# A change to a kernel

A Trainium2 kernel in raw Bass. Each change is traced through the code before it is run; then its result is given, and at the end why.

## The inputs

The reference program's inputs, by name, type and shape:

~~~text
L0_attn_X: float32 [2, 1024, 128]
L0_attn_Wq: float32 [128, 128]
L0_attn_Wv: float32 [128, 128]
L0_attn_q_norm_w: float32 [16, 8]
L0_attn_v_norm_w: float32 [16, 8]
L0_ffn_Wqkv: float32 [6, 128, 3072]
L0_ffn_q_scale: float32 [6, 64]
L0_ffn_k_scale: float32 [6, 64]
L0_ffn_Wo: float32 [6, 1024, 128]
L0_ffn_ln_g: float32 [6, 128]
L0_ffn_ln_b: float32 [6, 128]
L0_ffn_W1: float32 [6, 128, 682]
L0_ffn_b1: float32 [6, 682]
L0_ffn_W2: float32 [6, 341, 128]
L0_ffn_b2: float32 [6, 128]
~~~

## The kernel

This version passes the check below. Parts that the changes do not touch are left out, as marked.

~~~python
from contextlib import ExitStack
import concourse.bass as bass
from concourse import mybir
ALU = mybir.AluOpType
ACT = mybir.ActivationFunctionType
AX = mybir.AxisListType
F32 = mybir.dt.float32
I32 = mybir.dt.int32
P = 128
LAYERS = 6
# ... lines 11 to 16 stand in the diff
FT = INNER // P
WIN = 32
NW = P // WIN
FF = 341
FFT = [(0, 128), (128, 128), (256, FF - 256)]
LH, LD = 16, 8
LG = 4
LGH = LH // LG
# ... lines 25 to 31 left out
def bcast(ap, axis, count):
    wide = ap.unsqueeze(axis)
    shape = list(wide.shape)
    shape[axis] = count
    return wide.broadcast_to(shape)
def build(nc, x_in, wqv_in, lin_w_in, wqkv_in, scales_in, wo_in, w1_in, b1_in, w2_in, cols_in,
          square_in, head_in, head_cols_in, window_in, rope_in, out):
    with ExitStack() as ctx:
        def sb(name, shape, stack=ctx):
            return stack.enter_context(nc.sbuf_tensor(name, shape, F32))
        def sem(name, stack=ctx):
            return stack.enter_context(nc.semaphore(name))
        x1 = sb("x1", [P, NB, P])
        xT = sb("xT", [P, NB * P])
        square = sb("square", [P, 4, P])
        eps = sb("eps", [P, 2])
        ident, mean_w, causal, head_blocks = (square[:, k, :] for k in range(4))
        weights = Weights(nc, ctx, wqkv_in, scales_in, wo_in, w1_in, b1_in, w2_in, cols_in, window_in, rope_in)
        linear_attention(nc, ctx, x_in, wqv_in, lin_w_in, square_in, head_in, head_cols_in, weights,
                         x1, xT, square, eps)
        layers(nc, ctx, weights, xT, ident, mean_w, eps)
        last_norm(nc, ctx, x1, xT, ident, eps, out)
class Weights:
    def __init__(self, nc, ctx, wqkv_in, scales_in, wo_in, w1_in, b1_in, w2_in, cols_in, window_in, rope_in):
        def sb(name, shape):
            return ctx.enter_context(nc.sbuf_tensor(name, shape, F32))
        def sem(name):
            return ctx.enter_context(nc.semaphore(name))
# ... lines 60 to 68 left out
        self.tables_loaded, self.wqkv_loaded, self.wo_loaded, self.w1_loaded, self.w2_loaded = (
            sem("tables_loaded"), sem("wqkv_loaded"), sem("wo_loaded"), sem("w1_loaded"), sem("w2_loaded"))
# ... lines 71 to 73 left out
    def load_tables(self, sp):
# ... lines 75 to 78 left out
        for t, (at, rows) in enumerate(FFT):
            sp.dma_start(self.b1[0:rows, t, :], self.b1_in[at:at + rows, :]).then_inc(self.tables_loaded, 16)
# ... lines 81 to 89 left out
    def load_w2(self, sp, layer):
        for t, (at, rows) in enumerate(FFT):
            sp.dma_start(self.w2[0:rows, t, :], self.w2_in[bass.ds(layer, 1), at:at + rows, :]
                         .rearrange("a p n -> p (a n)")).then_inc(self.w2_loaded, 16)
class Norm:
    def __init__(self, nc, ctx, tag, eps):
        self.eps = eps
        def sb(name, shape):
            return ctx.enter_context(nc.sbuf_tensor(f"{tag}_{name}", shape, F32))
        def sem(name):
            return ctx.enter_context(nc.semaphore(f"{tag}_{name}"))
        self.sq, self.mean, self.var = sb("sq", [P, NB, P]), sb("mean", [P, NB]), sb("var", [P, NB])
        self.std, self.rstd = sb("std", [P, NB]), sb("rstd", [P, NB])
# ... lines 103 to 130 stand in the diff
            return ctx.enter_context(nc.sbuf_tensor(name, shape, F32))
        def sem(name):
            return ctx.enter_context(nc.semaphore(name))
        x = sb("x", [P, NB, P])
        wqv = sb("wqv", [P, 2 * P])
        lin_w = sb("lin_w", [P, 2 * P])
        head_of = sb("head_of", [P, LH])
        head_cols = sb("head_cols", [P, LGH, P // LG])
# ... lines 139 to 148 stand in the diff
        v_tok = sb("v_tok", [P, 2, P])
        k_feat = sb("k_feat", [P, 2, P])
        q_feat = sb("q_feat", [P, 2, P])
        q_heads = sb("q_heads", [P, 2, LH, P])
        v_heads = sb("v_heads", [P, 2, LG, LGH, P // LG])
        scores = sb("scores_lin", [P, 2, LH, P])
        state = sb("state", [P, P])
        delta = sb("delta", [P, P])
        oT = sb("oT", [P, P])
        ps = ctx.enter_context(nc.psum_tensor("ps_lin", [P, 4096], F32))
# ... lines 159 to 165 stand in the diff
            sem("qv_rooted"), sem("qv_inverted"), sem("qv_scaled"), sem("qv_weighted"))
        qsT_done, qsT_copied = sem("qsT_done"), sem("qsT_copied")
        q_staged, k_staged, v_staged = sem("q_staged"), sem("k_staged"), sem("v_staged")
        heads_cut, v_cut = sem("heads_cut"), sem("v_cut")
        scored, causal_cut = sem("scored"), sem("causal_cut")
        out_done, oT_copied, out_turned = sem("out_done"), sem("oT_copied"), sem("out_turned")
        out_copied, state_done = sem("out_copied"), sem("state_done")
        delta_cut, state_kept = sem("delta_cut"), sem("state_kept")
# ... lines 174 to 179 stand in the diff
            for n in range(2):
                step(n, n)
            with eng.Fori(1, NB // 2 - 1) as j:
                step(2 * j, 0)
                step(2 * j + 1, 1)
            for n in range(NB - 2, NB):
# ... lines 186 to 192 stand in the diff
            sp.dma_start(wqv[:, :], wqv_in).then_inc(w_loaded, 16)
            sp.dma_start(lin_w[:, :], lin_w_in.partition_broadcast(P)).then_inc(w_loaded, 16)
            weights.load_tables(sp)
            weights.load_wqkv(sp, 0)
            weights.load_wo(sp, 0)
            weights.load_w1(sp, 0)
            weights.load_w2(sp, 0)
# ... lines 200 to 222 stand in the diff
                for g in range(LG):
                    if not (isinstance(n, int) and n == 0):
                        pe.wait_ge(causal_cut, LG * (n - 1) + g + 1)
                    pe.matmul(psa[:, g * 512:(g + 1) * 512], k_feat[:, u, :],
                              q_heads[:, u, LGH * g:LGH * (g + 1), :], start=True, stop=True).then_inc(scored, 1)
            def turn_back(n):
                pe.wait_ge(oT_copied, n + 1)
                if not (isinstance(n, int) and n == 0):
                    pe.wait_ge(out_copied, n)
                pe.transpose(ps_turn, oT[:, :], ident).then_inc(out_turned, 1)
            def outputs(n, u):
# ... lines 234 to 238 left out
                pe.matmul(ps_out, state[:, :], qT[:, bass.ds(n * P, P)], start=True, stop=False,
                          skip_group_check=True)
                for h in range(LGH):
                    for g in range(LG):
                        rows = slice(g * (P // LG), (g + 1) * (P // LG))
                        last = pe.matmul(ps_out[rows, :], v_heads[:, u, g, h, :], scores[:, u, LGH * g + h, :],
                                         start=False, stop=(h == LGH - 1), skip_group_check=True)
                last.then_inc(out_done, 1)
# ... lines 247 to 251 left out
                if has_block(n + 1):
                    score(n + 1, 1 - u)
                if has_block(n - 1):
                    turn_back(n - 1)
                outputs(n, u)
# ... lines 257 to 281 stand in the diff
                act.activation(k_feat[:, u, :], xnT[:, bass.ds(n * P, P)], ACT.Copy).then_inc(k_staged, 1)
            def stage_v(n, u):
                act.activation(k_tok[:, u, :], xn[:, bass.ds(n, 1), :].rearrange("p a d -> p (a d)"), ACT.Copy)
                act.activation(v_tok[:, u, :], qv[:, bass.ds(n, 1), P:2 * P].rearrange("p a d -> p (a d)"),
                               ACT.Copy).then_inc(v_staged, 1)
            def copy_back(n):
                act.wait_ge(out_turned, n + 1)
                act.activation(o[:, bass.ds(n, 1), :].rearrange("p a d -> p (a d)"), ps_turn, ACT.Copy)\
                   .then_inc(out_copied, 1)
            def step(n, u):
# ... lines 292 to 295 left out
                    stage_k(n + 2, u)
                if has_block(n - 1):
                    copy_back(n - 1)
                act.wait_ge(out_done, n + 1)
                act.activation(oT[:, :], ps_out, ACT.Copy).then_inc(oT_copied, 1)
# ... lines 301 to 333 stand in the diff
                    dve.wait_ge(scored, LG * n + g + 1)
                    if not (isinstance(n, int) and n < 2):
                        dve.wait_ge(out_done, n - 1)
                    dve.tensor_tensor(scores[:, u, LGH * g:LGH * (g + 1), :],
                                      psa[:, g * 512:(g + 1) * 512].rearrange("p (h q) -> p h q", h=LGH),
                                      bcast(causal, 1, LGH), ALU.mult).then_inc(causal_cut, 1)
            cut_scores(0, 0)
            for b in range(BATCH):
                base = b * BPB
                dve.memset(state[:, :], 0.0).then_inc(state_kept, 1)
                def step(n, u):
# ... lines 345 to 347 left out
                    dve.tensor_tensor(delta[:, :], ps_state, head_blocks, ALU.mult).then_inc(delta_cut, 1)
                    if not (isinstance(n, int) and (n + 1) % BPB == 0):
                        dve.wait_ge(delta_cut, n + 1)
                        dve.wait_ge(state_kept, n + 1)
                        dve.tensor_tensor(state[:, :], state[:, :], delta[:, :], ALU.add)\
                           .then_inc(state_kept, 1)
                for n in range(2):
                    step(base + n, n)
                with dve.Fori(base // 2 + 1, (base + BPB) // 2 - 1) as j:
                    step(2 * j, 0)
# ... lines 358 to 378 stand in the diff
                                   ALU.mult).then_inc(heads_cut, 1)
            def cut_values(n, u):
                pool.wait_ge(v_staged, n + 1)
                pool.tensor_tensor(v_heads[:, u, :, :, :],
                                   bcast(v_tok[:, u, :].rearrange("p (g j) -> p g j", g=LG), 2, LGH),
                                   bcast(head_cols[:, :, :], 1, LG), ALU.mult).then_inc(v_cut, 1)
            def step(n, u):
                if has_block(n + 2):
                    pool.wait_ge(scored, LG * (n + 1))
                    cut_heads(n + 2, u)
                if has_block(n + 1):
                    if has_block(n - 1):
                        pool.wait_ge(out_done, n)
                    cut_values(n + 1, 1 - u)
            pool.wait_ge(c_loaded, 48)
            cut_heads(0, 0)
# ... lines 395 to 400 stand in the diff
            return ctx.enter_context(nc.sbuf_tensor(name, shape, F32))
        def sem(name):
            return ctx.enter_context(nc.semaphore(name))
        def psum(name):
            return ctx.enter_context(nc.psum_tensor(name, [P, 1024], F32))
# ... lines 406 to 419 left out
        qT = sb("qT", [P, FT, P])
# ... lines 421 to 440 left out
        names = (
# ... lines 442 to 447 left out
            "masked maxed summed inverted normed residual1 shifted2 carried2 centered hatted "
# ... lines 449 to 451 left out
        S = {name: sem(name) for name in names}
        S.update(tables_loaded=weights.tables_loaded, wqkv_loaded=weights.wqkv_loaded,
                 wo_loaded=weights.wo_loaded, w1_loaded=weights.w1_loaded, w2_loaded=weights.w2_loaded)
        block = ctx.enter_context(nc.Block())
# ... lines 456 to 468 left out
        def slot(n):
            return xT[:, bass.ds((n % NB) * P, P)]
        @block.sync
        def _(sp):
            def spread_v(n, u):
                turn = n + 1 if isinstance(n, int) else sp.snap(n + 1)
                sp.wait_ge(S["v_copied"], turn)
                sp.wait_ge(S["vwin_free"], turn)
                for s in range(2):
                    at = 2 * WIN * s
                    sp.dma_start(vwin[at:at + WIN, 0, s, :, :], vtok[P - WIN:P, 1 - u, s, :, :])\
                      .then_inc(S["v_spread"], 16)
                    sp.dma_start(vwin[at + WIN:at + 2 * WIN, 0, s, :, :], vtok[0:WIN, u, s, :, :])\
                      .then_inc(S["v_spread"], 16)
                    for w in range(1, NW):
                        sp.dma_start(vwin[at:at + 2 * WIN, w, s, :, :],
                                     vtok[WIN * (w - 1):WIN * (w + 1), u, s, :, :]).then_inc(S["v_spread"], 16)
            sp.wait_ge(S["cleared_pool"], 1)
            for n in range(4):
                spread_v(n, n % 2)
            with sp.Fori(0, LAYERS - 1) as layer:
                sp.wait_ge(S["v_proj"], 2 * NB * layer + 2)
                weights.load_wqkv(sp, layer + 1)
                with sp.Fori(2, NB // 2) as j:
                    spread_v(layer * NB + 2 * j, 0)
                    spread_v(layer * NB + 2 * j + 1, 1)
                used = sp.snap(NB * (layer + 1))
                spread_v(used, 0)
                sp.wait_ge(S["wo_done"], used)
                weights.load_wo(sp, layer + 1)
                spread_v(used + 1, 1)
                spread_v(used + 2, 0)
                sp.wait_ge(S["up_done"], used)
                weights.load_w1(sp, layer + 1)
                spread_v(used + 3, 1)
                sp.wait_ge(S["down_done"], used)
                weights.load_w2(sp, layer + 1)
            with sp.Fori((STEPS - NB) // 2 + 2, STEPS // 2) as j:
                spread_v(2 * j, 0)
                spread_v(2 * j + 1, 1)
        @block.tensor
        def _(pe):
            def project(n, u, k, dst, done):
                pe.wait_ge(S["staged1"], n + 1)
                pe.wait_ge(S["wqkv_loaded"], 16 * (n // NB + 1))
                for c in range(2):
                    w = wqkv[:, bass.ds((n // NB) % 2, 1), k * INNER + c * 512:k * INNER + (c + 1) * 512]
                    pe.matmul(dst[:, c * 512:(c + 1) * 512], xs1[:, u, 0:P], w.rearrange("p a n -> p (a n)"),
                              start=True, stop=True).then_inc(S[done], 1)
            def transpose_all(dst, src, done):
                for f in range(FT):
                    last = pe.transpose(dst[:, f * P:(f + 1) * P], src[:, f * P:(f + 1) * P], ident)
                last.then_inc(S[done], 1)
            def score(n, u, dst):
# ... lines 523 to 526 left out
                for f in range(FT):
                    for w in range(NW):
                        rows = slice(WIN * w, WIN * (w + 1))
                        last = pe.matmul(dst[rows, f * P:(f + 1) * P], qT[:, f, rows],
                                         kT[:, u, f, :, WIN * w:WIN * (w + 2)], start=True, stop=True)
                last.then_inc(S["scores_done"], 1)
            def attend(n, dst):
                pe.wait_ge(S["pT_copied"], n + 1)
                pe.wait_ge(S["v_spread"], SPREADS * (n + 1))
                for f in range(FT):
                    for w in range(NW):
                        rows = slice(WIN * w, WIN * (w + 1))
                        last = pe.matmul(dst[rows, f * P:(f + 1) * P], pT[:, f, rows], vwin[:, w, :, f, :],
                                         start=True, stop=True)
                last.then_inc(S["vwin_free"], 1)
            def out_project(n):
                pe.wait_ge(S["attnT_copied"], n + 1)
                pe.wait_ge(S["wo_loaded"], 16 * (n // NB + 1))
                for f in range(FT):
                    last = pe.matmul(pm[:, 512:512 + P], wo[:, f, :], attnT[:, f, :], start=(f == 0),
                                     stop=(f == FT - 1))
                last.then_inc(S["wo_done"], 1)
# ... lines 549 to 563 left out
            def ff_up(n, dst):
                pe.wait_ge(S["xn2_ready"], n + 1)
                pe.wait_ge(S["w1_loaded"], 16 * (n // NB + 1))
                for half in range(2):
                    for t, (at, rows) in enumerate(FFT):
                        last = pe.matmul(dst[0:rows, 512 * half + t * P:512 * half + (t + 1) * P],
                                         w1[:, half * FF + at:half * FF + at + rows], xn2[:, :],
                                         start=True, stop=True)
                last.then_inc(S["up_done"], 1)
            def ff_down(n):
# ... lines 574 to 577 left out
                for t, (at, rows) in enumerate(FFT):
                    last = pe.matmul(pm[:, 0:P], w2[0:rows, t, :], hid[0:rows, t, :], start=(t == 0),
                                     stop=(t == 2))
                last.then_inc(S["down_done"], 1)
# ... lines 582 to 642 left out
        def _(act):
            def stage(n, u):
# ... lines 645 to 652 left out
                act.activation(carry1[64:P, bass.ds(n % BPB + 1, 1)],
                               xT[64:P, bass.ds((n % NB) * P + P - 1, 1)], ACT.Copy).then_inc(S["carried1"], 1)
            def copy_k(n, u, src):
# ... lines 656 to 658 left out
                src = src[:, :].rearrange("p (f t) -> p f t", f=FT)
                for s in range(2):
                    rows = slice(64 * s, 64 * s + 64)
                    last = act.activation(kT[rows, u, :, s, WIN:WIN + P], src[rows, :, :], ACT.Copy)
                last.then_inc(S["kT_copied"], 1)
            def carry_k(n, u):
                act.wait_ge(S["kT_copied"], n + 1)
                for s in range(2):
                    rows = slice(64 * s, 64 * s + 64)
                    last = act.activation(kT[rows, 1 - u, :, s, 0:WIN], kT[rows, u, :, s, P:P + WIN], ACT.Copy)
                last.then_inc(S["k_carried"], 1)
            def square(n, k, src, proj, summed, done):
                if not (isinstance(n, int) and n == 0):
                    act.wait_ge(S[summed], n)
                for c in range(2):
                    act.wait_ge(S[proj], 2 * n + c + 1)
                    last = act.activation(squares[:, k, c * 512:(c + 1) * 512], src[:, c * 512:(c + 1) * 512],
                                          ACT.Square)
                last.then_inc(S[done], 1)
            def copy_v(n, u, src):
# ... lines 679 to 682 left out
                for c in range(2):
                    act.wait_ge(S["v_proj"], 2 * n + c + 1)
                    last = act.activation(vtok[:, u, :, 4 * c:4 * c + 4, :].rearrange("p s f d -> p f s d"),
                                          src[:, c * 512:(c + 1) * 512]
                                          .rearrange("p (f s d) -> p f s d", f=FT // 2, s=2), ACT.Copy)
                last.then_inc(S["v_copied"], 1)
# ... lines 689 to 692 left out
            def copy_out(src, dst, waits, done, n):
                act.wait_ge(S[waits], n + 1)
                act.activation(dst[:, :, :].rearrange("p f t -> p (f t)"), src[:, :], ACT.Copy)\
                   .then_inc(S[done], 1)
            def ff_square(n):
                act.wait_ge(S["centered"], n + 1)
                act.activation(xcsq[:, :], xc[:, :], ACT.Square).then_inc(S["xc_squared"], 1)
            def ff_gelu(n, src):
                act.wait_ge(S["up_done"], n + 1)
                for t, (at, rows) in enumerate(FFT):
                    last = act.activation(gate[0:rows, t, :], src[0:rows, 512 + t * P:512 + (t + 1) * P],
                                          ACT.Gelu, bias=b1[0:rows, t, bass.ds(2 * (n // NB) + 1, 1)])
                last.then_inc(S["gelued"], 1)
            def step(n, u):
                a, b, c = slots(u)
                if runs(n):
                    if not (isinstance(n, int) and n == 0):
                        act.wait_ge(S["warmed_exp"], n)
                    act.activation(warm_exp[:, :], eps[:, 0:1], ACT.Exp).then_inc(S["warmed_exp"], 1)
# ... lines 712 to 729 left out
                if runs(n - 2):
                    if not (isinstance(n, int) and n == 2):
                        act.wait_ge(S["warmed"], n - 2)
                    act.activation(warm[:, :], eps[:, 0:1], ACT.Gelu).then_inc(S["warmed"], 1)
# ... lines 734 to 741 left out
        def _(dve):
            def tables(n, u):
                dve.tensor_tensor(table[:, u, :, :].rearrange("p k d -> p (k d)"),
                                  rope[:, bass.ds(n % BPB, 1), :, :].rearrange("p a k d -> p (a k d)"),
                                  scales[:, bass.ds(n // NB, 1), :, :].rearrange("p a k d -> p (a k d)"),
                                  ALU.mult).then_inc(S["tabled"], 1)
            def turn(n, u, k, src, squared, turned, added):
                dve.wait_ge(S[squared], n + 1)
                if not (isinstance(n, int) and n == 0):
                    dve.wait_ge(S[added], n)
                cos = table[:, u, 2 * k, :]
                v = src[:, :].rearrange("p (h a d) -> p h a d", h=HEADS, a=2)
                dve.tensor_tensor(rot[:, u, k, :, :, :].rearrange("p h a d -> p h (a d)"),
                                  src[:, :].rearrange("p (h d) -> p h d", h=HEADS),
                                  bcast(cos, 1, HEADS), ALU.mult).then_inc(S[turned], 1)
                for a in range(2):
                    sin = table[:, u, 2 * k + 1, 32 * a:32 * a + 32]
                    dve.tensor_tensor(rot_sin[:, k, :, a, :], v[:, :, 1 - a, :], bcast(sin, 1, HEADS),
                                      ALU.mult).then_inc(S[turned], 1)
            def norm_square(n, k, folded, summed):
                dve.wait_ge(S[folded], n + 1)
                dve.tensor_reduce(ss[:, k, :], squares[:, k, :].rearrange("p (h a d) -> p h a d", h=HEADS, a=2)
                                  [:, :, 0, :], AX.X, ALU.add).then_inc(S[summed], 1)
            def find_roots(n):
# ... lines 766 to 781 left out
                dve.tensor_scalar(root[:, :].bitcast(I32), minus_half[:, :].bitcast(I32), -0.5, GUESS,
                                  ALU.mult, ALU.add).then_inc(S["refined"], 1)
                for i in range(NEWTON):
# ... lines 785 to 791 left out
                    dve.scalar_tensor_tensor(out=root[:, :], in0=root_t[:, :], scalar=1.5, in1=root[:, :],
                                             op0=ALU.add, op1=ALU.mult).then_inc(S["refined"], 1)
            def mask(n, u, src):
# ... lines 795 to 797 left out
                dve.tensor_tensor(sm[:, :, :], src[:, :].rearrange("p (h k) -> p h k", h=HEADS),
                                  bcast(m, 1, HEADS), ALU.add).then_inc(S["masked"], 1)
                dve.wait_ge(S["masked"], n + 1)
                dve.tensor_reduce(rowmax[:, :], sm[:, :, :], AX.X, ALU.max).then_inc(S["maxed"], 1)
            def sums(n):
                dve.wait_ge(S["exped"], n + 1)
                dve.tensor_reduce(rowsum[:, :], probs[:, :, :], AX.X, ALU.add).then_inc(S["summed"], 1)
                dve.wait_ge(S["summed"], n + 1)
                dve.reciprocal(rinv[:, :], rowsum[:, :]).then_inc(S["inverted"], 1)
            def normalise(n, src):
                dve.wait_ge(S["vwin_free"], n + 2)
                dve.wait_ge(S["inverted"], n + 1)
                dve.tensor_tensor(attn[:, :, :], src[:, :].rearrange("p (h d) -> p h d", h=HEADS),
                                  bcast(rinv[:, :], 2, DH), ALU.mult).then_inc(S["normed"], 1)
            def residual1(n):
                dve.wait_ge(S["wo_done"], n + 1)
                y, x = pm[:, 512:512 + P], slot(n)
                dve.tensor_tensor(xs2[0:64, 0:P], y[0:64, :], x[0:64, :], ALU.add)
                dve.tensor_tensor(xs2[64:P, 1:P + 1], y[64:P, :], x[64:P, :], ALU.add).then_inc(S["shifted2"], 1)
# ... lines 817 to 820 left out
                dve.tensor_tensor(x, y, x, ALU.add).then_inc(S["residual1"], 1)
                dve.tensor_copy(carry2[64:P, bass.ds(n % BPB + 1, 1)], xs2[64:P, P:P + 1])\
                   .then_inc(S["carried2"], 1)
            def center(n):
                dve.wait_ge(S["mean_done"], n + 1)
                dve.tensor_tensor(xc[:, :], xs2[:, 0:P], pm[:, 512:512 + P], ALU.subtract)\
                   .then_inc(S["centered"], 1)
            def ff_norm(n):
                dve.wait_ge(S["rstd_spread"], n + 1)
                dve.tensor_tensor(xhat[:, :], xc[:, :], pm[:, 0:P], ALU.mult).then_inc(S["hatted"], 1)
                dve.wait_ge(S["hatted"], n + 1)
                layer = n // NB
                dve.tensor_scalar(xn2[:, :], xhat[:, :], cols[:, 0, bass.ds(layer, 1)],
                                  cols[:, 1, bass.ds(layer, 1)], ALU.mult, ALU.add)\
                   .then_inc(S["xn2_ready"], 1)
            def ff_gate(n, src):
                dve.wait_ge(S["gelued"], n + 1)
                for t, (at, rows) in enumerate(FFT):
                    dve.scalar_tensor_tensor(out=hid[0:rows, t, :], in0=src[0:rows, t * P:(t + 1) * P],
                                             scalar=b1[0:rows, t, bass.ds(2 * (n // NB), 1)],
                                             in1=gate[0:rows, t, :], op0=ALU.add, op1=ALU.mult)\
                       .then_inc(S["gated"], 1)
            def residual2(n):
                dve.wait_ge(S["down_done"], n + 1)
                dve.wait_ge(S["residual1"], n + 1)
                dve.scalar_tensor_tensor(out=slot(n), in0=pm[:, 0:P], scalar=cols[:, 2, bass.ds(n // NB, 1)],
                                         in1=slot(n), op0=ALU.add, op1=ALU.add).then_inc(S["x_ready"], 1)
            def step(n, u):
# ... lines 849 to 869 left out
                if runs(n - 1):
                    center(n - 1)
# ... lines 872 to 883 left out
        @block.gpsimd
        def _(pool):
            pool.memset(vtok[:, :, :, :, :], 0.0).then_inc(S["cleared_pool"], 1)
            pool.memset(kT[:, :, :, :, :], 0.0).then_inc(S["cleared_pool"], 1)
            pool.memset(vwin[:, :, :, :, :], 0.0).then_inc(S["vwin_free"], 1)
            def add(n, u, k, turned, added):
                pool.wait_ge(S[turned], 3 * (n + 1))
                r = rot[:, u, k, :, :, :].rearrange("p h a d -> p h (a d)")
                pool.tensor_tensor(r, r, rot_sin[:, k, :, :, :].rearrange("p h a d -> p h (a d)"), ALU.add)\
                    .then_inc(S[added], 1)
            def fold(n, k, squared, folded):
                pool.wait_ge(S[squared], n + 1)
                halves = squares[:, k, :].rearrange("p (h a d) -> p h a d", h=HEADS, a=2)
                pool.tensor_tensor(halves[:, :, 0, :], halves[:, :, 0, :], halves[:, :, 1, :], ALU.add)\
                    .then_inc(S[folded], 1)
            def scale(n, u, k, added, scaled):
                pool.wait_ge(S[added], n + 1)
                pool.wait_ge(S["refined"], ROOT_OPS * (n + 1))
                r = rot[:, u, k, :, :, :].rearrange("p h a d -> p h (a d)")
                pool.tensor_tensor(r, r, bcast(root[:, k * HEADS:(k + 1) * HEADS], 2, DH), ALU.mult).then_inc(S[scaled], 1)
            def take_max(n):
                pool.wait_ge(S["maxed"], n + 1)
                pool.tensor_tensor(sm[:, :, :], sm[:, :, :], bcast(rowmax[:, :], 2, 2 * WIN), ALU.subtract)\
                    .then_inc(S["max_taken"], 1)
            def step(n, u):
                if runs(n + 1):
                    scale(n + 1, 1 - u, 1, "k_added", "k_scaled")
                if runs(n):
                    take_max(n)
                if runs(n + 1):
                    scale(n + 1, 1 - u, 0, "q_added", "q_scaled")
                if runs(n + 2):
                    fold(n + 2, 1, "k_squared", "k_folded")
                    fold(n + 2, 0, "q_squared", "q_folded")
                    add(n + 2, u, 1, "k_turned", "k_added")
                    add(n + 2, u, 0, "q_turned", "q_added")
            run(pool, step)
def last_norm(nc, outer, x1, xT, ident, eps, out):
    with ExitStack() as ctx:
        y = ctx.enter_context(nc.sbuf_tensor("y", [P, NB, P], F32))
        ps = ctx.enter_context(nc.psum_tensor("ps_last", [P, NB * P], F32))
        turned = ctx.enter_context(nc.semaphore("turned"))
        added = ctx.enter_context(nc.semaphore("added"))
# ... lines 927 to 951 stand in the diff
    causal = (i[:, None] <= i[None, :]).astype(float)
    blocks = (i[:, None] // LD == i[None, :] // LD).astype(float)
    square = np.stack([eye, np.full((P, P), 1.0 / P), causal, blocks], 1).astype(np.float32)
    head = (i[:, None] // LD == np.arange(LH)[None, :]).astype(np.float32)
    cols = (np.arange(P // LG)[None, :] // LD == np.arange(LGH)[:, None]).reshape(-1).astype(np.float32)
# ... lines 957 to 967 left out
    scale = base[None, :] ** power[:, None]
    cos, sin = np.cos(freqs), np.sin(freqs)
    both = lambda a, b: np.concatenate([a, b], -1)
    parts = [both(cos * scale, cos * scale), both(-sin * scale, sin * scale),
             both(cos / scale, cos / scale), both(-sin / scale, sin / scale)]
    rope = np.stack(parts, 1).reshape(BPB, P, 4, DH).transpose(1, 0, 2, 3).astype(np.float32)
    return square, head, cols, window, np.ascontiguousarray(rope)
def kernel(L0_attn_X, L0_attn_Wq, L0_attn_Wv, L0_attn_q_norm_w, L0_attn_v_norm_w, L0_ffn_Wqkv,
# ... lines 976 to 983 left out
    laid = {
        "x": a(L0_attn_X).reshape(BATCH * SEQ, P),
        "wqv": np.concatenate([a(L0_attn_Wq).T, a(L0_attn_Wv).T], 1),
        "lin_w": np.concatenate([a(L0_attn_q_norm_w).reshape(-1), a(L0_attn_v_norm_w).reshape(-1)]),
# ... lines 988 to 1004 left out
~~~

## The check

Each version is built for the chip and then run in the instruction-level simulator with its race detector on. The run must end, and the outputs must be finite and agree with the reference within bounds. A version can fail by a data race, a semaphore race, a deadlock, NaN or inf, wrong values, a read of memory that it has not written, or a refusal by the build. The simulator fills memory that was never written with NaN and refuses most reads of bytes that still belong to an earlier tile.

## Change 1, to the kernel above

~~~diff
--- before.py
+++ after.py
@@ -11,6 +11,8 @@
 BATCH, SEQ = 2, 1024
 BPB = SEQ // P
 NB = BATCH * BPB
+PARTS = 4
+PB = NB // PARTS
 STEPS = LAYERS * NB
 HEADS, DH = 16, 64
 INNER = HEADS * DH
@@ -103,28 +105,47 @@
         self.summed, self.meaned, self.centered = sem("summed"), sem("meaned"), sem("centered")
         self.squared, self.varsum, self.rooted = sem("squared"), sem("varsum"), sem("rooted")
         self.inverted, self.done = sem("inverted"), sem("done")
-    def vector(self, dve, k, src, dst):
-        dve.tensor_reduce(self.mean[:, :], src, AX.X, ALU.add).then_inc(self.summed, 1)
-        dve.wait_ge(self.summed, k)
-        dve.tensor_scalar(self.mean[:, :], self.mean[:, :], 1.0 / P, None, ALU.mult).then_inc(self.meaned, 1)
-        dve.wait_ge(self.meaned, k)
-        dve.tensor_tensor(dst, src, bcast(self.mean[:, :], 2, P), ALU.subtract).then_inc(self.centered, 1)
-        dve.wait_ge(self.squared, k)
-        dve.tensor_reduce(self.var[:, :], self.sq[:, :, :], AX.X, ALU.add).then_inc(self.varsum, 1)
-        dve.wait_ge(self.rooted, k)
-        dve.reciprocal(self.rstd[:, :], self.std[:, :]).then_inc(self.inverted, 1)
-        dve.wait_ge(self.inverted, k)
-        dve.tensor_tensor(dst, dst, bcast(self.rstd[:, :], 2, P), ALU.mult).then_inc(self.done, 1)
-    def scalar(self, act, k, dst):
-        act.wait_ge(self.centered, k)
-        act.activation(self.sq[:, :, :], dst, ACT.Square).then_inc(self.squared, 1)
-        act.wait_ge(self.varsum, k)
-        act.activation(self.std[:, :], self.var[:, :], ACT.Sqrt, scale=1.0 / P, bias=self.eps)\
-           .then_inc(self.rooted, 1)
+    def vector(self, dve, k, src, dst, ready):
+        def center(q):
+            at, mean = PARTS * k + q + 1, self.mean[:, q * PB:(q + 1) * PB]
+            ready(q)
+            dve.tensor_reduce(mean, src(q), AX.X, ALU.add).then_inc(self.summed, 1)
+            dve.wait_ge(self.summed, at)
+            dve.tensor_scalar(mean, mean, 1.0 / P, None, ALU.mult).then_inc(self.meaned, 1)
+            dve.wait_ge(self.meaned, at)
+            dve.tensor_tensor(dst(q), src(q), bcast(mean, 2, P), ALU.subtract).then_inc(self.centered, 1)
+        def sum_squares(q):
+            dve.wait_ge(self.squared, PARTS * k + q + 1)
+            dve.tensor_reduce(self.var[:, q * PB:(q + 1) * PB], self.sq[:, q * PB:(q + 1) * PB, :], AX.X, ALU.add)\
+               .then_inc(self.varsum, 1)
+        def scale(q):
+            at, rstd = PARTS * k + q + 1, self.rstd[:, q * PB:(q + 1) * PB]
+            dve.wait_ge(self.rooted, at)
+            dve.reciprocal(rstd, self.std[:, q * PB:(q + 1) * PB]).then_inc(self.inverted, 1)
+            dve.wait_ge(self.inverted, at)
+            dve.tensor_tensor(dst(q), dst(q), bcast(rstd, 2, P), ALU.mult).then_inc(self.done, 1)
+        for i in range(PARTS + 2):
+            if i < PARTS:
+                center(i)
+            if 0 <= i - 1 < PARTS:
+                sum_squares(i - 1)
+            if i >= 2:
+                scale(i - 2)
+    def scalar(self, act, k, dst, rooted=None):
+        for i in range(PARTS + 1):
+            if i < PARTS:
+                act.wait_ge(self.centered, PARTS * k + i + 1)
+                act.activation(self.sq[:, i * PB:(i + 1) * PB, :], dst(i), ACT.Square).then_inc(self.squared, 1)
+            if i >= 1:
+                part = slice((i - 1) * PB, i * PB)
+                act.wait_ge(self.varsum, PARTS * k + i)
+                act.activation(self.std[:, part], self.var[:, part], ACT.Sqrt, scale=1.0 / P, bias=self.eps)\
+                   .then_inc(self.rooted, 1)
+                if rooted:
+                    rooted(i - 1)
 def linear_attention(nc, outer, x_in, wqv_in, lin_w_in, square_in, head_in, head_cols_in, weights,
                      x1, xT, square, eps):
     ident, _, causal, head_blocks = (square[:, k, :] for k in range(4))
-    HALF = NB // 2
     NH2 = 2 * LH
     with ExitStack() as ctx:
         def sb(name, shape):
@@ -139,10 +160,10 @@
         xn = sb("xn", [P, NB, P])
         xnT = sb("xnT", [P, NB * P])
         qv = sb("qv", [P, NB, 2 * P])
-        qvsq = sb("qvsq", [P, HALF, 2 * P])
-        qvss = sb("qvss", [P, HALF * NH2])
-        qvstd = sb("qvstd", [P, HALF * NH2])
-        qvr = sb("qvr", [P, HALF * NH2])
+        qvsq = sb("qvsq", [P, 2, PB, 2 * P])
+        qvss = sb("qvss", [P, 2, PB * NH2])
+        qvstd = sb("qvstd", [P, 2, PB * NH2])
+        qvr = sb("qvr", [P, 2, PB * NH2])
         qT = sb("qT_lin", [P, NB * P])
         o = sb("o", [P, NB, P])
         k_tok = sb("k_tok", [P, 2, P])
@@ -159,7 +180,8 @@
         psa = ps[:, 0:2048]
         psb = ps[:, 2048:4096]
         ps_out, ps_state, ps_turn = ps[:, 2048:2048 + P], ps[:, 2560:2560 + P], ps[:, 3072:3072 + P]
-        x_loaded, w_loaded, c_loaded = sem("x_loaded"), sem("w_loaded"), sem("c_loaded")
+        x_loaded = [sem(f"x{q}_loaded") for q in range(PARTS)]
+        w_loaded, c_loaded = sem("w_loaded"), sem("c_loaded")
         keysT_done, keysT_copied = sem("keysT_done"), sem("keysT_copied")
         qv_done, qv_squared, qv_summed = sem("qv_done"), sem("qv_squared"), sem("qv_summed")
         qv_rooted, qv_inverted, qv_scaled, qv_weighted = (
@@ -174,6 +196,12 @@
         x1_summed, xT_done, eps_set = sem("x1_summed"), sem("xT_done"), sem("eps_set")
         norm = Norm(nc, ctx, "ln", eps[:, 0:1])
         block = ctx.enter_context(nc.Block())
+        def part(tile):
+            return lambda q: tile[:, q * PB:(q + 1) * PB, :]
+        def bank(q):
+            return slice(q * PB * P, (q + 1) * PB * P)
+        def qv_place(q):
+            return psb[:, (q % 2) * PB * 2 * P:(q % 2 + 1) * PB * 2 * P]
         def has_block(n):
             return not isinstance(n, int) or 0 <= n < NB
         def run(eng, step):
@@ -186,7 +214,9 @@
                 step(n, n % 2)
         @block.sync
         def _(sp):
-            sp.dma_start(x[:, :, :], x_in.rearrange("(n p) d -> p n d", p=P)).then_inc(x_loaded, 16)
+            for q in range(PARTS):
+                sp.dma_start(part(x)(q), x_in[q * PB * P:(q + 1) * PB * P, :].rearrange("(n p) d -> p n d", p=P))\
+                  .then_inc(x_loaded[q], 16)
             sp.dma_start(square[:, :, :], square_in).then_inc(c_loaded, 16)
             sp.dma_start(head_of[:, :], head_in).then_inc(c_loaded, 16)
             sp.dma_start(head_cols[:, :, :], head_cols_in.rearrange("(h j) -> h j", h=LGH).partition_broadcast(P)).then_inc(c_loaded, 16)
@@ -200,23 +230,32 @@
         @block.tensor
         def _(pe):
             pe.wait_ge(c_loaded, 48)
-            pe.wait_ge(norm.done, 1)
-            for n in range(NB):
-                last = pe.transpose(psa[:, n * P:(n + 1) * P], xn[:, n, :], ident)
-            last.then_inc(keysT_done, 1)
-            pe.wait_ge(w_loaded, 32)
-            pe.wait_ge(keysT_copied, 1)
-            for g, dst in enumerate((psb, psa)):
-                for n in range(HALF):
-                    last = pe.matmul(dst[:, n * 2 * P:(n + 1) * 2 * P],
-                                     xnT[:, (g * HALF + n) * P:(g * HALF + n + 1) * P], wqv[:, :],
+            def turn_keys(q):
+                pe.wait_ge(norm.done, q + 1)
+                for n in range(q * PB, (q + 1) * PB):
+                    last = pe.transpose(psa[:, n * P:(n + 1) * P], xn[:, n, :], ident)
+                last.then_inc(keysT_done, 1)
+            def project(q):
+                if q >= 2:
+                    pe.wait_ge(qv_scaled, q - 1)
+                pe.wait_ge(keysT_copied, q + 1)
+                for n in range(PB):
+                    last = pe.matmul(qv_place(q)[:, n * 2 * P:(n + 1) * 2 * P],
+                                     xnT[:, (q * PB + n) * P:(q * PB + n + 1) * P], wqv[:, :],
                                      start=True, stop=True)
                 last.then_inc(qv_done, 1)
-            pe.wait_ge(qv_weighted, 2)
-            for n in range(NB):
-                last = pe.transpose(psa[:, n * P:(n + 1) * P], qv[:, n, 0:P], ident)
-            last.then_inc(qsT_done, 1)
-            pe.wait_ge(qsT_copied, 1)
+            turn_keys(0)
+            pe.wait_ge(w_loaded, 32)
+            for q in range(1, PARTS):
+                turn_keys(q)
+                project(q - 1)
+            project(PARTS - 1)
+            for q in range(PARTS):
+                pe.wait_ge(qv_weighted, q + 1)
+                for n in range(q * PB, (q + 1) * PB):
+                    last = pe.transpose(psa[:, n * P:(n + 1) * P], qv[:, n, 0:P], ident)
+                last.then_inc(qsT_done, 1)
+            pe.wait_ge(qsT_copied, PARTS)
             def score(n, u):
                 pe.wait_ge(k_staged, n + 1)
                 pe.wait_ge(heads_cut, n + 1)
@@ -257,25 +296,34 @@
             score(0, 0)
             run(pe, step)
             turn_back(NB - 1)
-            pe.wait_ge(norm.done, 3)
-            for n in range(NB):
-                last = pe.transpose(psa[:, n * P:(n + 1) * P], o[:, n, :], ident)
-            last.then_inc(xT_done, 1)
+            for q in range(PARTS):
+                pe.wait_ge(norm.done, 2 * PARTS + q + 1)
+                for n in range(q * PB, (q + 1) * PB):
+                    last = pe.transpose(psa[:, n * P:(n + 1) * P], o[:, n, :], ident)
+                last.then_inc(xT_done, 1)
         @block.scalar
         def _(act):
             act.wait_ge(eps_set, 2)
-            norm.scalar(act, 1, xn[:, :, :])
-            act.wait_ge(keysT_done, 1)
-            act.activation(xnT[:, :], psa, ACT.Copy).then_inc(keysT_copied, 1)
-            for g, src in enumerate((psb, psa)):
-                act.wait_ge(qv_done, g + 1)
-                act.activation(qvsq[:, :, :], src.rearrange("p (n d) -> p n d", n=HALF), ACT.Square)\
-                   .then_inc(qv_squared, 1)
-                act.wait_ge(qv_summed, g + 1)
-                act.activation(qvstd[:, :], qvss[:, :], ACT.Sqrt, scale=1.0 / LD, bias=eps[:, 1:2])\
-                   .then_inc(qv_rooted, 1)
-            act.wait_ge(qsT_done, 1)
-            act.activation(qT[:, :], psa, ACT.Copy).then_inc(qsT_copied, 1)
+            def copy_keys(q):
+                act.wait_ge(keysT_done, q + 1)
+                act.activation(xnT[:, bank(q)], psa[:, bank(q)], ACT.Copy).then_inc(keysT_copied, 1)
+            norm.scalar(act, 0, part(xn), rooted=lambda q: copy_keys(q - 1) if q else None)
+            copy_keys(PARTS - 1)
+            for i in range(PARTS + 1):
+                if i < PARTS:
+                    if i >= 2:
+                        act.wait_ge(qv_summed, i - 1)
+                    act.wait_ge(qv_done, i + 1)
+                    act.activation(qvsq[:, i % 2, :, :], qv_place(i).rearrange("p (n d) -> p n d", n=PB),
+                                   ACT.Square).then_inc(qv_squared, 1)
+                if i >= 1:
+                    u = (i - 1) % 2
+                    act.wait_ge(qv_summed, i)
+                    act.activation(qvstd[:, u, :], qvss[:, u, :], ACT.Sqrt, scale=1.0 / LD, bias=eps[:, 1:2])\
+                       .then_inc(qv_rooted, 1)
+            for q in range(PARTS):
+                act.wait_ge(qsT_done, q + 1)
+                act.activation(qT[:, bank(q)], psa[:, bank(q)], ACT.Copy).then_inc(qsT_copied, 1)
             def stage_q(n, u):
                 act.activation(q_feat[:, u, :], qT[:, bass.ds(n * P, P)], ACT.Copy).then_inc(q_staged, 1)
             def stage_k(n, u):
@@ -301,33 +349,36 @@
                 if has_block(n + 2):
                     act.wait_ge(state_done, n + 1)
                     stage_v(n + 2, u)
-            act.wait_ge(qsT_copied, 1)
-            act.wait_ge(keysT_copied, 1)
-            act.wait_ge(qv_weighted, 2)
+            act.wait_ge(qsT_copied, PARTS)
+            act.wait_ge(qv_weighted, PARTS)
             for n in range(2):
                 stage_q(n, n)
                 stage_k(n, n)
                 stage_v(n, n)
             run(act, step)
             copy_back(NB - 1)
-            norm.scalar(act, 2, o[:, :, :])
-            norm.scalar(act, 3, o[:, :, :])
-            act.wait_ge(xT_done, 1)
-            act.activation(xT[:, :], psa, ACT.Copy)
+            def copy_x(q):
+                act.wait_ge(xT_done, q + 1)
+                act.activation(xT[:, bank(q)], psa[:, bank(q)], ACT.Copy)
+            norm.scalar(act, 1, part(o))
+            norm.scalar(act, 2, part(o), rooted=lambda q: copy_x(q - 1) if q else None)
+            copy_x(PARTS - 1)
         @block.vector
         def _(dve):
-            dve.wait_ge(x_loaded, 16)
-            norm.vector(dve, 1, x[:, :, :], xn[:, :, :])
-            for g, src in enumerate((psb, psa)):
-                dve.wait_ge(qv_squared, g + 1)
-                dve.tensor_reduce(qvss[:, :], qvsq[:, :, :].rearrange("p n (h d) -> p (n h) d", d=LD),
-                                  AX.X, ALU.add).then_inc(qv_summed, 1)
-                dve.wait_ge(qv_rooted, g + 1)
-                dve.reciprocal(qvr[:, :], qvstd[:, :]).then_inc(qv_inverted, 1)
-                dve.wait_ge(qv_inverted, g + 1)
-                dst = qv[:, g * HALF:(g + 1) * HALF, :].rearrange("p n (h d) -> p (n h) d", d=LD)
-                dve.tensor_tensor(dst, src.rearrange("p (m d) -> p m d", d=LD), bcast(qvr[:, :], 2, LD),
-                                  ALU.mult).then_inc(qv_scaled, 1)
+            norm.vector(dve, 0, part(x), part(xn), lambda q: dve.wait_ge(x_loaded[q], 16))
+            for i in range(PARTS + 1):
+                if i < PARTS:
+                    dve.wait_ge(qv_squared, i + 1)
+                    dve.tensor_reduce(qvss[:, i % 2, :], qvsq[:, i % 2, :, :].rearrange("p n (h d) -> p (n h) d", d=LD),
+                                      AX.X, ALU.add).then_inc(qv_summed, 1)
+                if i >= 1:
+                    q, u = i - 1, (i - 1) % 2
+                    dve.wait_ge(qv_rooted, i)
+                    dve.reciprocal(qvr[:, u, :], qvstd[:, u, :]).then_inc(qv_inverted, 1)
+                    dve.wait_ge(qv_inverted, i)
+                    dve.tensor_tensor(part(qv)(q).rearrange("p n (h d) -> p (n h) d", d=LD),
+                                      qv_place(q).rearrange("p (m d) -> p m d", d=LD),
+                                      bcast(qvr[:, u, :], 2, LD), ALU.mult).then_inc(qv_scaled, 1)
             dve.wait_ge(c_loaded, 48)
             def cut_scores(n, u):
                 for g in range(LG):
@@ -358,21 +409,17 @@
                     step(2 * j + 1, 1)
                 for n in range(base + BPB - 2, base + BPB):
                     step(n, n % 2)
-            dve.wait_ge(out_copied, NB)
-            norm.vector(dve, 2, o[:, :, :], o[:, :, :])
-            dve.wait_ge(norm.done, 2)
-            dve.tensor_tensor(x1[:, :, :], x[:, :, :], o[:, :, :], ALU.add).then_inc(x1_summed, 1)
-            dve.wait_ge(x1_summed, 1)
-            norm.vector(dve, 3, x1[:, :, :], o[:, :, :])
+            norm.vector(dve, 1, part(o), part(o), lambda q: dve.wait_ge(out_copied, PB * (q + 1)))
+            norm.vector(dve, 2, part(x1), part(o), lambda q: dve.wait_ge(x1_summed, q + 1))
         @block.gpsimd
         def _(pool):
             pool.memset(eps[:, 0:1], 1e-5).then_inc(eps_set, 1)
             pool.memset(eps[:, 1:2], 1e-8).then_inc(eps_set, 1)
             pool.wait_ge(w_loaded, 32)
-            for g in range(2):
-                pool.wait_ge(qv_scaled, g + 1)
-                part = qv[:, g * HALF:(g + 1) * HALF, :]
-                pool.tensor_tensor(part, part, bcast(lin_w[:, :], 1, HALF), ALU.mult).then_inc(qv_weighted, 1)
+            for q in range(PARTS):
+                pool.wait_ge(qv_scaled, q + 1)
+                pool.tensor_tensor(part(qv)(q), part(qv)(q), bcast(lin_w[:, :], 1, PB), ALU.mult)\
+                    .then_inc(qv_weighted, 1)
             def cut_heads(n, u):
                 pool.wait_ge(q_staged, n + 1)
                 pool.tensor_tensor(q_heads[:, u, :, :], bcast(q_feat[:, u, :], 1, LH), bcast(head_of[:, :], 2, P),
@@ -395,6 +442,9 @@
             cut_values(0, 0)
             cut_heads(1, 1)
             run(pool, step)
+            for q in range(PARTS):
+                pool.wait_ge(norm.done, PARTS + q + 1)
+                pool.tensor_tensor(part(x1)(q), part(x)(q), part(o)(q), ALU.add).then_inc(x1_summed, 1)
 def layers(nc, outer, weights, xT, ident, mean_w, eps):
     with ExitStack() as ctx:
         def sb(name, shape):
@@ -927,25 +977,33 @@
         stored = ctx.enter_context(nc.semaphore("stored"))
         norm = Norm(nc, ctx, "ln_last", eps[:, 0:1])
         block = ctx.enter_context(nc.Block())
+        def part(tile):
+            return lambda q: tile[:, q * PB:(q + 1) * PB, :]
         @block.tensor
         def _(pe):
-            for n in range(NB):
-                last = pe.transpose(ps[:, n * P:(n + 1) * P], xT[:, n * P:(n + 1) * P], ident)
-            last.then_inc(turned, 1)
+            for q in range(PARTS):
+                for n in range(q * PB, (q + 1) * PB):
+                    last = pe.transpose(ps[:, n * P:(n + 1) * P], xT[:, n * P:(n + 1) * P], ident)
+                last.then_inc(turned, 1)
         @block.scalar
         def _(act):
-            norm.scalar(act, 1, y[:, :, :])
+            norm.scalar(act, 0, part(y))
         @block.vector
         def _(dve):
-            dve.wait_ge(turned, 1)
-            norm.vector(dve, 1, ps[:, :].rearrange("p (n d) -> p n d", n=NB), y[:, :, :])
-            dve.wait_ge(norm.done, 1)
-            dve.tensor_tensor(y[:, :, :], y[:, :, :], x1[:, :, :], ALU.add).then_inc(added, 1)
+            norm.vector(dve, 0, lambda q: ps[:, q * PB * P:(q + 1) * PB * P].rearrange("p (n d) -> p n d", n=PB),
+                        part(y), lambda q: dve.wait_ge(turned, q + 1))
+        @block.gpsimd
+        def _(pool):
+            for q in range(PARTS):
+                pool.wait_ge(norm.done, q + 1)
+                pool.tensor_tensor(part(y)(q), part(y)(q), part(x1)(q), ALU.add).then_inc(added, 1)
         @block.sync
         def _(sp):
-            sp.wait_ge(added, 1)
-            sp.dma_start(out.rearrange("(n p) d -> p n d", p=P), y[:, :, :]).then_inc(stored, 16)
-            sp.wait_ge(stored, 16)
+            for q in range(PARTS):
+                sp.wait_ge(added, q + 1)
+                sp.dma_start(out[q * PB * P:(q + 1) * PB * P, :].rearrange("(n p) d -> p n d", p=P), part(y)(q))\
+                  .then_inc(stored, 16)
+            sp.wait_ge(stored, 16 * PARTS)
 def _constants(np):
     eye = np.eye(P)
     i = np.arange(P)
~~~

### Trace

**Step 1. The diff, hunk by hunk.**
- Constants: `PARTS = 4`, `PB = NB // PARTS` = 4, with NB = 16.
- `Norm`: `vector` and `scalar` run in four parts, k starts at 0, and counts become `PARTS * k + q + 1`. `ready` and `rooted` callbacks are added.
- `qvsq`, `qvss`, `qvstd`, `qvr` become two-slot; `HALF` goes.
- `x_loaded` becomes four semaphores; `part`, `bank` and `qv_place` are new; x arrives by four DMAs.
- PE: `turn_keys`, `project`, the qv transposes and the final transposes go by part.
- ACT: `copy_keys`, the qv squares and roots, the qT copies and `copy_x` go by part. `wait_ge(keysT_copied, 1)` is removed.
- DVE: qv scaling in parts; `ready` waits on `out_copied` and `x1_summed`; the x1 add leaves DVE.
- Pool: weighting in four parts, and the x1 add.
- `last_norm`: four parts, the final add on Pool, four stores.

**Step 2. Shapes and space.** `qvsq` was 8·256 = 2048 floats and is now 2·4·256 = 2048. `qvss` was 8·32 = 256 and is now 2·128 = 256. No SBUF growth. `tensor_reduce` takes [P,128,8] to [P,128], matching `qvss[:, i % 2, :]`. `bcast(mean, 2, P)` gives [P,4,128], equal to `src(q)`. `bcast(qvr[:, u, :], 2, LD)` gives [P,128,8], equal to the `psb` view of 1024 columns.

**Step 3. Does the norm pipeline deadlock?** DVE i=0: center 0. i=1: center 1, then squared ≥ 1. i=2: center 2, squared ≥ 2, rooted ≥ 1, done=1. ACT i=0: centered 1, square 0. i=1: centered 2, square 1, varsum 1, root 0. i=2: square 2, varsum 2, root 1. At the end ACT i=4 needs varsum 4; DVE gives it at i=4 from squared 4, which ACT gave at i=3. No cycle inside the norm.

**Step 4. Does `copy_keys` inside it close a cycle?** After root 1 ACT waits for keysT_done 1, so PE needs done 1, from DVE i=2. That needs squared 2 and rooted 1, both already given. After root 2, copy 1 needs done 2, from DVE i=3; squared 3 and rooted 2 exist. After root 3, copy 2 needs `turn_keys(2)`, queued behind `project(0)`, which needs keysT_copied 1. Copy 3 needs `turn_keys(3)`, behind `project(1)`, which needs copied 2. `project(2)`, with its `wait_ge(qv_scaled, q - 1)`, stands after `turn_keys(3)`. ACT therefore reaches the qv stage.

**Step 5. The qv stage.** ACT i=0 squares part 0 (banks 4, 5). i=1 squares part 1 (banks 6, 7), waits summed 1, roots 0. DVE i=1 sums part 1, waits rooted 1, scales part 0: qv_scaled=1. PE `project(2)` then rewrites banks 4 and 5. ACT i=2 needs qv_done 3, squares, waits summed 2, roots 1. DVE i=2 waits squared 3 and rooted 2, giving scaled 2; `project(3)` follows for ACT i=3. DVE i=4 needs rooted 4, given at ACT i=4 after summed 4. The stage ends.

**Step 6. Can two engines meet in a PSUM bank?** The Trainium skill's PSUM page makes any two engines on one bank × quadrant at once an error, so banks must be walked. `bank(q)` is 512 fp32, exactly bank q. PE writes bank q+1 while ACT copies bank q. For qv, DVE reads q's banks only after rooted q+1, behind ACT's square; PE returns only after qv_scaled. DVE scaling part 1 (6, 7) against ACT squaring part 2 (4, 5) is disjoint. The second transposes into bank q follow PE's own earlier `wait_ge(keysT_copied, q + 1)`. Banks stay separate.

**Step 7. Two-slot reuse.**
- `qvsq[0]` at ACT i=2 waits `qv_summed` 1.
- `qvss[0]` is rewritten at DVE i=2, after rooted 1 was waited at i=1.
- `qvstd[0]` is rewritten at ACT i=3 after summed 3; DVE waited inverted 1 before issuing that sum.
- `qvr[0]` is rewritten at DVE i=3. Is its reader, the part 0 scaling, finished? DVE waited squared 3, which descends from qv_done 3, and `project(2)` waited qv_scaled 1. For slot 1, squared 4 descends from scaled 2 the same way.

**Step 8. The removed self-wait on ACT.** The Vector page warns that queue order does not make a same-engine read-after-write safe. `stage_k` reads `xnT`, written by `copy_keys`. `project(3)` waits keysT_copied 4, increments qv_done to 4, and ACT waits `qv_done, i + 1` at i=3. The chain replaces the wait. `qT` and `qv` keep `qsT_copied, PARTS` and `qv_weighted, PARTS`. `xn` for `stage_v` was complete at norm.done 4, inherited through keysT_done 4.

**Step 9. The second norm starts early on o.** `out_copied, PB * (q + 1)` gives 4, 8, 12, 16. ACT copies blocks in order, so part 0 is blocks 0 to 3, complete. ACT may still write later blocks, which are disjoint. DVE is past its last step, so this wait withholds nothing printed that PE's steps wait for. In place, `summed` and `meaned` separate the reduce from the subtract.

**Step 10. The x1 add on Pool.** Pool waits norm.done 5 to 8; DVE's k=1 gives exactly 4+q+1. All operands are SBUF, which Pool may use. x(q) was waited on its own semaphore by DVE, and that order is inherited through done. DVE k=2 overwrites o(q) only after `x1_summed, q + 1`, so Pool has read it. Removing `wait_ge(norm.done, 2)` raises reuse of `rstd`: its k=1 reader raised done 4+q+1, Pool waited it, and x1_summed carries it to DVE. `mean`, `var`, `std` and `sq` are covered by centered, rooted, inverted and varsum.

**Step 11. The third norm's tail.** PE waits 9 to 12, and k=2 yields 8+q+1. After root 1 ACT waits xT_done 1; that needs scale 0 at DVE i=2, whose center 2 needs x1_summed 3, hence done 7, already complete in k=1. No cycle. PE writes `psa` bank q while `copy_x` reads an earlier bank.

**Step 12. `last_norm`.** PE fills bank q and raises turned; DVE reads that bank alone. Pool adds x1 to y(q) after done q+1, when DVE and ACT are finished with it. Each store waits `added, q + 1`, and the last wait is 64 = 16·4, the full total, so no partial DMA count is relied upon. `c_loaded` 48 and `w_loaded` 32 are also full totals.

**Step 13. Left-out lines.** Some step bodies are not printed, so a further use of `HALF` there cannot be checked. The printed uses are all replaced.

**Step 14. Weighing.** No fault was found. The riskiest new access is `project(2)` writing banks 4 and 5 while DVE works on qv; `pe.wait_ge(qv_scaled, q - 1)` closes it. Next is DVE's third norm overwriting o, closed by `dve.wait_ge(x1_summed, q + 1)`. The forecast is that this version passes.

Verdict before the run: it passes the check (chance of passing: 91 in 100).

### Result

The version passed the check.

## Why change 1 passed

A near version failed with a semaphore race:

~~~text
SemaphoreRace: DVE (I-648) waits for semaphore $105 x_loaded >= 16, which can be met by SP (I-52) (incremented it to 16) and also by SP (I-55) (incremented it to 64): on hardware the wait may pass after either.
~~~

From that version to this one:

~~~diff
--- before.py
+++ after.py
@@ -181,5 +181,6 @@
         psb = ps[:, 2048:4096]
         ps_out, ps_state, ps_turn = ps[:, 2048:2048 + P], ps[:, 2560:2560 + P], ps[:, 3072:3072 + P]
-        x_loaded, w_loaded, c_loaded = sem("x_loaded"), sem("w_loaded"), sem("c_loaded")
+        x_loaded = [sem(f"x{q}_loaded") for q in range(PARTS)]
+        w_loaded, c_loaded = sem("w_loaded"), sem("c_loaded")
         keysT_done, keysT_copied = sem("keysT_done"), sem("keysT_copied")
         qv_done, qv_squared, qv_summed = sem("qv_done"), sem("qv_squared"), sem("qv_summed")
@@ -216,5 +217,5 @@
             for q in range(PARTS):
                 sp.dma_start(part(x)(q), x_in[q * PB * P:(q + 1) * PB * P, :].rearrange("(n p) d -> p n d", p=P))\
-                  .then_inc(x_loaded, 16)
+                  .then_inc(x_loaded[q], 16)
             sp.dma_start(square[:, :, :], square_in).then_inc(c_loaded, 16)
             sp.dma_start(head_of[:, :], head_in).then_inc(c_loaded, 16)
@@ -365,5 +366,5 @@
         @block.vector
         def _(dve):
-            norm.vector(dve, 0, part(x), part(xn), lambda q: dve.wait_ge(x_loaded, 16 * (q + 1)))
+            norm.vector(dve, 0, part(x), part(xn), lambda q: dve.wait_ge(x_loaded[q], 16))
             for i in range(PARTS + 1):
                 if i < PARTS:
~~~

It could most easily have broken at the first reduce. x now arrives by four DMAs in flight together, and DVE starts on a part before the others have landed. `x_loaded = [sem(f"x{q}_loaded") for q in range(PARTS)]`, `.then_inc(x_loaded[q], 16)` and `dve.wait_ge(x_loaded[q], 16)` keep it right: each wait needs the full 16 of the one DMA that writes that part.

The near version used one `x_loaded` with waits of `16 * (q + 1)`. Its message says that the wait for 16 can be met by SP I-52, which brought it to 16, and also by SP I-55, which brought it to 64. These are likely the first and last x loads, since four loads of 16 make 64. The message says only that on hardware the wait may pass after either. The rule behind it stands in the Trainium skill's DMA page: DMAs complete in no fixed order, and increments of two DMAs in flight on one semaphore can together fill the count before the earlier one has landed. `center(0)` could then read bytes of x that have not arrived; the effect on a chip was not run.

`w_loaded`, `c_loaded` and `stored` are still shared by several DMAs. Their printed waits are for the full totals 32, 48 and 64, which no subset of the increments can reach.

The trace in hindsight. The forecast was right. Steps 3 to 5 close the deadlock question and steps 6 to 11 the reuse of banks and slots; their counts recompute. The point that the near version broke got only a listing in step 1, "`x_loaded` becomes four semaphores", a clause in step 10, "x(q) was waited on its own semaphore by DVE", and the full-total remark in step 12. The trace never asked what a shared `x_loaded` would have allowed. Step 13 rested on left-out lines, a possible further use of `HALF`; the pass settles that the version builds and runs with those lines. It settles nothing about a chip.

To carry over. When one load is split into several DMAs with a wait per part, check that each partial wait is on a semaphore that only that part's DMA increments; a shared semaphore is sound only for a wait on the full total, or where every increment that the wait does not count is ordered after the wait or after the increments that it counts.
